# A change to a kernel

A Trainium2 kernel in Tile. Each change is traced through the code before it is run; then its result is given, and at the end why.

## The inputs

The reference program's inputs, by name, type and shape:

~~~text
L0_attn_x: float32 [16, 512, 128]
L0_attn_qkv_w: float32 [128, 128]
L0_attn_temp: float32 [16, 1]
L0_attn_out_w: float32 [128, 128]
L0_attn_out_b: float32 [128]
L0_ffn_W1: float32 [4, 128, 512]
L0_ffn_b1: float32 [4, 512]
L0_ffn_W2: float32 [4, 512, 128]
L0_ffn_b2: float32 [4, 128]
L0_ffn_Wg: float32 [128, 4]
L0_ffn_bg: float32 [4]
L1_attn_w_qkv: float32 [128, 384]
L1_attn_w_proj: float32 [128, 128]
L1_attn_b_proj: float32 [128]
L1_ffn_expert_sel: float32 [32, 128]
L1_ffn_keys: float32 [32, 128, 64]
L1_ffn_values: float32 [32, 64, 128]
~~~

## The kernel

This version passes the check below.

~~~python
from contextlib import ExitStack
import concourse.bass as bass
import concourse.tile as tile
from concourse import mybir
from concourse._compat import with_exitstack
from concourse.masks import make_identity
F32 = mybir.dt.float32
F32R = mybir.dt.float32r
BF16 = mybir.dt.bfloat16
I32 = mybir.dt.int32
AF = mybir.ActivationFunctionType
ALU = mybir.AluOpType
AX = mybir.AxisListType
PSUM = bass.MemoryType.PSUM
DRAM = bass.MemoryType.DRAM
P = 128
NB = 16
T = 4
N = T * P
H = 16
HD = 8
E0, NC0 = 4, 4
E1, NC1 = 32, 16
UE = P // E1
TOPK = 4
LN_EPS = 1e-5
SCALE = HD**-0.5
HR = 3 * HD
KS = 4 * HR
KM = KS + 8
NKZ = 4
VS = 16
BLK = 256
BT = BLK // P
GROUPS = (((0, 4), (4, 10), (10, 16)), ((0, 4), (4, 10), (10, 16)))
XG = 9
GM = max(b - a for k in GROUPS for a, b in k)
MAXBLK = GM * N // BLK + E0 - 1
RING = 5
AHEAD = 1
GATES = 4
STATS = 6
FILL = 1
LEAD_IN = 11
LEAD = 24
BANKS_GELU = {"p1": 3, "p2": 2, "acc": 1, "mi": 2}
BANKS = {"p1": 3, "p2": 3, "acc": 1, "mi": 1}
SHARED = {"pr0": "hs", "pr1": "hh", "onl": "rb", "stage": "hh", "rope": "hl"}
@with_exitstack
def macaron(ctx: ExitStack, tc: tile.TileContext, a: dict, out: bass.AP):
    nc = tc.nc
    vec, act, gps, sync = nc.vector, nc.scalar, nc.gpsimd, nc.sync
    const = ctx.enter_context(tc.tile_pool(name="const", bufs=1))
    work = ctx.enter_context(tc.tile_pool(name="work", bufs=1))
    dram = ctx.enter_context(tc.tile_pool(name="dram", bufs=1, space=DRAM))
    pools = {"work": work, "const": const}
    banks = {}
    def share_psum(**bufs):
        if banks:
            pools["psum_stack"].close()
        stack = pools["psum_stack"] = ctx.enter_context(ExitStack())
        pools["ps"] = stack.enter_context(tc.tile_pool(name="ps", bufs=1, space=PSUM, reuse_waits="tile"))
        banks.update(bufs)
    share_psum(**BANKS_GELU)
    def psum(tag, shape=(P, N), dtype=F32):
        return pools["ps"].tile(list(shape), dtype, tag=tag, name=tag, bufs=banks[tag])
    def sb(tag, shape=(P, N), dtype=F32, bufs=1, pool="work"):
        return pools[pool].tile(list(shape), dtype, tag=SHARED.get(tag, tag), name=tag, bufs=bufs)
    def bc(ap, shape):
        return ap.to_broadcast(list(shape))
    def mm(out_, lhsT, rhs, start, stop):
        nc.tensor.matmul(out_, lhsT=lhsT, rhs=rhs, start=start, stop=stop)
    def mm3(out_, w, xs, start=True, stop=True):
        mm(out_, w[1], xs[0], start, False)
        mm(out_, w[0], xs[1], False, False)
        mm(out_, w[0], xs[0], False, stop)
    x = []
    def load_x(b):
        xb = const.tile([P, T, P], F32, tag=f"x{b}", name=f"x{b}")
        sync.dma_start(out=xb, in_=a["x"][b].rearrange("(p t) d -> p t d", t=T))
        x.append(xb)
    def held(name, shape, src, dtype=F32, pool="const"):
        t = sb(name, shape, dtype, pool=pool)
        sync.dma_start(out=t, in_=src)
        return t
    def split(name, cols, src, pool="const"):
        parts = [sb(name + p, (P, cols), F32R, pool=pool) for p in "hl"]
        for c in range(0, cols, N):
            w = min(N, cols - c)
            st = sb("stage", bufs=RING)[:, :w]
            sync.dma_start(out=st, in_=src[:, c : c + w])
            hi, lo = (p[:, c : c + w] for p in parts)
            act.copy(hi, st)
            vec.tensor_tensor(lo, st, hi, ALU.subtract)
        return parts
    def swap_pool(old, new, side):
        if old:
            stacks[old].close()
        stacks[new] = ctx.enter_context(ExitStack())
        pools[new] = stacks[new].enter_context(
            tc.tile_pool(name=new, bufs=1, side=side, reuse_waits="tile")
        )
    stacks = {}
    swap_pool(None, "lanes", "left")
    swap_pool(None, "early", "right")
    for b in range(*GROUPS[0][0]):
        load_x(b)
    ident = const.tile([P, P], F32, tag="ident", name="ident")
    make_identity(nc, ident)
    identb = const.tile([P, P], BF16, tag="identb", name="identb")
    vec.tensor_copy(identb, ident)
    identr = const.tile([P, P], F32R, tag="identr", name="identr")
    vec.tensor_copy(identr, ident)
    mhalf = const.tile([P, T], F32, tag="mhalf", name="mhalf")
    gps.memset(mhalf, -0.5)
    wg = held("wg", (P, E0), a["wg"])
    bg = held("bg", (P, E0), a["bg"])
    rank = held("rank", (P, E0), a["rank"])
    below = held("below", (P, P), a["below"], BF16)
    ones = held("ones", (P, P), a["ones"], BF16)
    onesf = held("onesf", (P, T * NB), a["onesf"])
    starts = held("starts", (P, MAXBLK), a["starts"])
    b1 = held("b1", (P, NC0, E0), a["b1"])
    b2 = held("b2", (P, E0), a["b2"])
    b2h = const.tile([P, E0], F32, tag="b2h", name="b2h")
    vec.tensor_scalar(b2h, b2, 0.5, None, ALU.mult)
    zero = sb("yrow", (P, BLK), bufs=2, pool="early")
    vec.memset(zero, 0.0)
    nblk = lambda k, g: (GROUPS[k][g][1] - GROUPS[k][g][0]) * N // BLK + E0 - 1
    rows_in, rows_out = [], []
    for g in range(max(len(k) for k in GROUPS)):
        n = max(nblk(k, g) for k in range(2) if g < len(GROUPS[k]))
        rows_in.append(dram.tile([n * BLK, P], F32, tag=f"rin{g}", name=f"rin{g}"))
        rows_out.append(dram.tile([n * BLK, P], F32, tag=f"rout{g}", name=f"rout{g}"))
    def clear(g, lo, hi):
        sync.dma_start(
            out=rows_in[g][lo * BLK : hi * BLK, :].rearrange("(p r) d -> p r d", p=P),
            in_=bc(zero.rearrange("p (r d) -> p r d", d=P)[:, :1, :], (P, (hi - lo) * BLK // P, P)),
        )
    w1s = dram.tile([E0, P, 2, NC0 * P], F32, tag="w1s", name="w1s")
    def stash(e):
        st = sb("stage", bufs=RING)
        sync.dma_start(out=st, in_=a["w1"][e])
        hi = sb("hs", dtype=F32R, bufs=RING)
        act.copy(hi, st)
        lo = sb("hl", dtype=F32R, bufs=RING)
        vec.tensor_tensor(lo, st, hi, ALU.subtract)
        yield
        for i, part in enumerate((hi, lo)):
            sync.dma_start(out=w1s[e, :, i, :], in_=part.bitcast(F32))
    def normed(bs, who, where, eng=None):
        most, *small = {"s": (STATS, F32, 2, "lanes"), "g": (GATES, F32, 2, "early")}.get(who, (1, F32, 2))
        n = len(bs)
        st = sb(who + "st", (P, most, T, 6), *small)
        mv = sb(who + "mv", (P, most, T, 2), *small)
        for i, b in enumerate(bs):
            for t in range(T):
                vec.bn_stats(st[:, i, t, :], x[b][:, t, :])
                vec.bn_aggr(mv[:, i, t, :], st[:, i, t, :])
        rs = sb(who + "rs", (P, most, T), *small)
        vec.tensor_scalar(rs[:, :n, :], mv[:, :n, :, 1], LN_EPS, None, ALU.add)
        gps.tensor_tensor(rs[:, :n, :], rs[:, :n, :], bc(mhalf[:, None, :], (P, n, T)), ALU.pow)
        yield
        xns = []
        for i, b in enumerate(bs):
            tag, bufs, pool = where(i)
            xn = sb(tag, (P, T, P), bufs=bufs, pool=pool)
            for t in range(T):
                (eng or vec).tensor_scalar(
                    xn[:, t, :], x[b][:, t, :], mv[:, i, t, 0:1], rs[:, i, t : t + 1], ALU.subtract, ALU.mult
                )
            xns.append(xn)
        return xns
    def turned(xn, ring="mi"):
        tp = psum(ring, xn.shape)
        for t in range(xn.shape[1]):
            nc.tensor.transpose(tp[:, t, :], xn[:, t, :], ident)
        return tp.rearrange("p t d -> p (t d)")
    def halves(tp, tags, bufs=1, pool="work"):
        xh = sb(tags[0], tp.shape, F32R, bufs, pool)
        act.copy(xh, tp)
        xl = sb(tags[1], tp.shape, F32R, bufs, pool)
        vec.tensor_tensor(xl, tp, xh, ALU.subtract)
        return xh, xl
    def add_back(b, yt, ring="mi"):
        tp = psum(ring, (P, T, P))
        for t in range(T):
            nc.tensor.transpose(tp[:, t, :], yt[:, t * P : (t + 1) * P], ident)
        vec.tensor_tensor(x[b], tp, x[b], ALU.add)
    def abreast(gens):
        gens = list(gens)
        while gens:
            gens = [g for g in gens if next(g, StopIteration) is not StopIteration]
            yield
    def staggered(gens):
        gens, live = list(gens), []
        while gens or live:
            live += gens[:1]
            del gens[:1]
            live = [g for g in live if next(g, StopIteration) is not StopIteration]
            yield
    groups = {}
    rows = {}
    def gates(k, g, bs):
        lo, hi = GROUPS[k][g]
        if bs[0] == lo:
            groups[k, g] = {"oh": sb("oh", (P, T * GM, E0), BF16, bufs=4, pool="early")}
        oh = groups[k, g]["oh"]
        xns = yield from normed(bs, "g", lambda i: ("xg", XG, "early"))
        yield
        yield from abreast(gate(k, b, xn, oh[:, (b - lo) * T : (b - lo + 1) * T, :]) for b, xn in zip(bs, xns))
    def gate(k, b, xn, oh):
        rows[k, b] = xn
        xf = sb("xf", bufs=GATES, pool="early")
        act.copy(xf, turned(xn))
        yield
        lp = psum("mi", (P, T, E0))
        for t in range(T):
            mm(lp[:, t, :], xf[:, t * P : (t + 1) * P], wg, True, True)
        lg = sb("lg0", (P, T, E0), bufs=GATES, pool="early")
        vec.tensor_tensor(lg, lp, bc(bg[:, None, :], (P, T, E0)), ALU.add)
        yield
        mx = sb("mx0", (P, T), bufs=GATES, pool="early")
        vec.tensor_reduce(mx, lg, AX.X, ALU.max)
        eq = sb("eq0", (P, T, E0), bufs=GATES, pool="early")
        vec.tensor_tensor(eq, lg, bc(mx[:, :, None], (P, T, E0)), ALU.is_equal)
        rk = sb("rk0", (P, T, E0), bufs=GATES, pool="early")
        vec.tensor_tensor(rk, eq, bc(rank[:, None, :], (P, T, E0)), ALU.mult)
        mr = sb("mr0", (P, T), bufs=GATES, pool="early")
        vec.tensor_reduce(mr, rk, AX.X, ALU.max)
        vec.tensor_tensor(oh, rk, bc(mr[:, :, None], (P, T, E0)), ALU.is_equal)
    def place(k, g):
        lo, hi = GROUPS[k][g]
        n = (hi - lo) * T
        nb = nblk(k, g)
        oh = groups[k, g]["oh"][:, :n, :]
        flat = oh.rearrange("p n e -> p (n e)")
        cp = psum("mi", (P, 2, n, E0))
        mm(cp[:, 0, :, :].rearrange("p n e -> p (n e)"), ones, flat, True, True)
        mm(cp[:, 1, :, :].rearrange("p n e -> p (n e)"), below, flat, True, True)
        cnt = sb("cnt", (P, T * GM, E0), pool="early")[:, :n, :]
        vec.tensor_copy(cnt, cp[:, 0, :, :])
        off = sb("off", (P, T * GM, E0), pool="early")[:, :n, :]
        vec.tensor_tensor(off, cp[:, 1, :, :], cnt, ALU.subtract)
        cum = sb("cum", (P, E0, T * GM), pool="early")[:, :, :n]
        for e in range(E0):
            vec.tensor_tensor_scan(cum[:, e, :], onesf[:, :n], cnt[:, :, e], 0.0, ALU.mult, ALU.add)
        vec.tensor_tensor(off, off, cum.rearrange("p e n -> p n e"), ALU.add)
        al = sb("al", (P, E0), I32, pool="early")
        vec.tensor_scalar(al, cum[:, :, n - 1], float(BLK - 1), None, ALU.add)
        sh = BLK.bit_length() - 1
        vec.tensor_scalar(al, al, sh, sh, ALU.logical_shift_right, ALU.logical_shift_left)
        alf = sb("alf", (P, E0), pool="early")
        vec.tensor_copy(alf, al)
        st = sb("st", (P, E0), pool="early")
        vec.tensor_tensor_scan(st, onesf[:, :E0], alf, 0.0, ALU.mult, ALU.add)
        vec.tensor_tensor(st, st, alf, ALU.subtract)
        vec.tensor_tensor(off, off, bc(st[:, None, :], (P, n, E0)), ALU.add)
        vec.tensor_tensor(off, off, oh, ALU.mult)
        posf = sb("posf", (P, T * GM), pool="early")[:, :n]
        vec.tensor_reduce(posf, off, AX.X, ALU.add)
        pos = sb("pos", (P, T * GM), I32, bufs=4, pool="early")
        groups[k, g]["placed"] = vec.tensor_copy(pos[:, :n], posf)
        groups[k, g]["pos"] = pos
        ge = sb("ge", (P, MAXBLK, E0), pool="early")[:, :nb, :]
        vec.tensor_tensor(
            ge, bc(starts[:, :nb, None], (P, nb, E0)), bc(st[:, None, :], (P, nb, E0)), ALU.is_ge
        )
        ids = sb("ids", (P, MAXBLK), bufs=2, pool="early")
        vec.tensor_reduce(ids[:, :nb], ge, AX.X, ALU.add)
        idi = sb("idi", (P, MAXBLK), I32, bufs=4, pool="early")
        vec.tensor_scalar(idi[:, :nb], ids[:, :nb], -1.0, None, ALU.add)
        groups[k, g]["ids"] = idi
        vec.tensor_tensor(ge[:, :, : E0 - 1], ge[:, :, : E0 - 1], ge[:, :, 1:], ALU.subtract)
        bp = sb("bp", (P, MAXBLK, NC0 + 1, E0), pool="early")[:, :nb, :, :]
        for c in range(NC0):
            vec.tensor_tensor(bp[:, :, c, :], ge, bc(b1[:, None, c, :], (P, nb, E0)), ALU.mult)
        vec.tensor_tensor(bp[:, :, NC0, :], ge, bc(b2h[:, None, :], (P, nb, E0)), ALU.mult)
        bias = sb("bias", (P, MAXBLK, NC0 + 1), bufs=4, pool="early")
        vec.tensor_reduce(bias[:, :nb, :], bp, AX.X, ALU.add)
        groups[k, g]["bias"] = bias
    def scatter(k, g):
        lo, hi = GROUPS[k][g]
        pos = groups[k, g]["pos"]
        key = f"scatter{k}{g}"
        for b in range(lo, hi):
            for t in range(T):
                i = (b - lo) * T + t
                ins = gps.indirect_dma_start(
                    out=rows_in[g][:, :],
                    out_offset=bass.IndirectOffsetOnAxis(ap=pos[:, i : i + 1], axis=0),
                    in_=rows[k, b][:, t, :],
                    in_offset=None,
                ).ins
                if i:
                    tc.declare_no_dep(ins, group=key, reason="no two tokens have the same position")
                tc.add_to_no_dep_group(key, ins)
                yield
    def load_block(k, g, j):
        e = nc.values_load(
            groups[k, g]["ids"][0:1, j : j + 1],
            engines=[mybir.EngineType.SP],
            min_val=0,
            max_val=E0 - 1,
            skip_runtime_bounds_check_because="it counts which of the E0 experts start by then, less one",
        )
        xb = sb("xb", (P, BT, P), bufs=AHEAD + 1, pool="early")
        groups[k, g]["load"] = sync.dma_start(
            out=xb, in_=rows_in[g][j * BLK : (j + 1) * BLK, :].rearrange("(p t) d -> p t d", t=BT)
        )
        w1 = sb("bw1", (P, 2, NC0 * P), F32R, bufs=AHEAD + 1, pool="early")
        sync.dma_start(out=w1.bitcast(F32), in_=w1s[bass.ds(e, 1)].rearrange("o p k n -> p (o k) n"))
        w2 = sb("bw2", (P, NC0 * P), bufs=AHEAD + 1, pool="early")
        sync.dma_start(out=w2, in_=a["w2"][bass.ds(e, 1)].rearrange("o p n -> p (o n)"))
        return halves(turned(xb, "p2"), ("bxh", "bxl"), AHEAD + 1, "early"), (w1[:, 0, :], w1[:, 1, :]), w2
    def block(k, g, j, xs, w1, w2):
        bias = groups[k, g]["bias"]
        acc = psum("acc", (P, BLK))
        for c in range(NC0):
            hp = psum("p1", (P, BLK))
            mm3(hp, [m[:, c * P : (c + 1) * P] for m in w1], xs)
            hs = sb("hs", (P, BLK), bufs=RING)
            act.activation(hs, hp, AF.Gelu, bias=bias[:, j, c : c + 1])
            mm(acc, w2[:, c * P : (c + 1) * P], hs, c == 0, c == NC0 - 1)
        yt = sb("ysT", (P, BT, P), bufs=2, pool="early")
        act.activation(
            yt.rearrange("p t d -> p (t d)"), acc, AF.Identity, bias=bias[:, j, NC0 : NC0 + 1], scale=0.5
        )
        yr = sb("yrow", (P, BT, P), bufs=2, pool="early")
        vec.tensor_copy(yr, turned(yt, "p2").rearrange("p (t d) -> p t d", t=BT))
        sync.dma_start(out=rows_out[g][j * BLK : (j + 1) * BLK, :].rearrange("(p t) d -> p t d", t=BT), in_=yr)
    def blocks(k, g, due=()):
        n = nblk(k, g)
        due = list(due)
        for j in range(n + AHEAD):
            if len(due) <= j < n:
                due.append(load_block(k, g, j))
            if j >= AHEAD:
                block(k, g, j - AHEAD, *due.pop(0))
    def gather(k, g, b):
        pos = groups[k, g]["pos"]
        for t in range(T):
            i = (b - GROUPS[k][g][0]) * T + t
            gps.indirect_dma_start(
                out=x[b][:, t, :],
                out_offset=None,
                in_=rows_out[g][: nblk(k, g) * BLK, :],
                in_offset=bass.IndirectOffsetOnAxis(ap=pos[:, i : i + 1], axis=0),
                compute_op=ALU.add,
            )
    def stats(bs):
        xns = yield from normed(bs, "s", lambda i: lane_ring(i, 0))
        yield
        yield from abreast(stat(*c) for c in zip(bs, xns, range(STATS)))
    def lane_ring(lane, i):
        if lane < 2:
            return f"s{i}", 2, "work"
        if lane < 4:
            return ("hh", "hl")[lane - 2], RING, "work"
        return f"f{lane}{i}", 1, "lanes"
    def stat(b, xn, lane):
        def buf(tag, shape=(P, N), dtype=F32):
            if tag in ("s0", "s1", "s2", "s3", "s4"):
                ring, bufs, pool = lane_ring(lane, int(tag[1]))
                return sb(ring, shape, dtype, bufs, pool)
            return sb(tag, shape, dtype, STATS, "lanes")
        tp = turned(xn)
        xh = buf("s1", dtype=F32R)
        act.copy(xh, tp)
        xl = buf("s2", dtype=F32R)
        vec.tensor_tensor(xl, tp, xh, ALU.subtract)
        xs = (xh, xl)
        yield
        wp = psum("mi")
        mm3(wp, wtok, xs)
        wsq = buf("s4")
        ss = buf("ss", (P, 1))
        act.activation(wsq, wp, AF.Square, accum_out=ss)
        w = buf("s3")
        vec.tensor_copy(w, wp)
        yield
        rn = buf("rn", (P, 1))
        vec.tensor_scalar(rn, ss, 1e-24, None, ALU.max)
        vec.reciprocal(rn, rn)
        hn = buf("hn", (P, H))
        vec.tensor_scalar(hn, headt, rn, None, ALU.mult)
        yield
        sp = psum("mi", (P, T, H))
        for t in range(T):
            mm(sp[:, t, :], wsq[:, t * P : (t + 1) * P], hn, True, True)
        mx = buf("mxs", (P, T))
        vec.tensor_reduce(mx, sp, AX.X, ALU.max)
        ex = buf("exs", (P, T, H))
        vec.tensor_tensor(ex, sp, bc(mx[:, :, None], (P, T, H)), ALU.subtract)
        act.activation(ex, ex, AF.Exp)
        yield
        den = buf("dens", (P, T))
        vec.tensor_reduce(den, ex, AX.X, ALU.add)
        rden = buf("rdens", (P, T))
        vec.reciprocal(rden, den)
        pi = buf("pi", (P, T, H))
        vec.tensor_tensor(pi, ex, bc(rden[:, :, None], (P, T, H)), ALU.mult)
        pix = buf("s0", (P, T * H, HD))
        vec.tensor_copy(pix, bc(pi.rearrange("p t h -> p (t h)")[:, :, None], (P, T * H, HD)))
        yield
        tp = turned(pix.rearrange("p (t h) d -> p t (h d)", t=T))
        pit = buf("s2")
        spi = buf("spi", (P, 1))
        act.activation(pit, tp, AF.Copy, accum_out=spi)
        prod = buf("s1")
        dr = buf("dr", (P, 1))
        vec.scalar_tensor_tensor(prod, pit, 1.0, wsq, ALU.mult, ALU.mult, accum_out=dr)
        rp = buf("rp", (P, 1))
        vec.tensor_scalar(rp, spi, 1e-8, None, ALU.add)
        vec.reciprocal(rp, rp)
        at = buf("at", (P, 1))
        vec.tensor_scalar(at, dr, rp, 1.0, ALU.mult, ALU.add)
        vec.reciprocal(at, at)
        ot = buf("s4")
        vec.scalar_tensor_tensor(ot, w, at, pit, ALU.mult, ALU.mult)
        yield
        yp = psum("mi")
        mm(yp, wout, ot, True, True)
        yt = buf("s1")
        act.activation(yt, yp, AF.Identity, bias=bout, scale=-1.0)
        yield
        add_back(b, yt)
    relu_in = {}
    def relu_prep(b):
        (xn,) = yield from normed((b,), "r", lambda i: ("s0", 2, "work"))
        yield
        tp = turned(xn)
        xs = halves(tp, ("s1", "s2"), 2)
        xf = sb("s4", bufs=2)
        act.copy(xf, tp)
        yield
        lp = psum("mi", (P, T, E1))
        for t in range(T):
            mm(lp[:, t, :], xf[:, t * P : (t + 1) * P], wsel, True, True)
        g = sb("g", (P, T, E1 + TOPK))
        vec.memset(g[:, :, E1:], -1.0)
        act.activation(g[:, :, :E1], lp, AF.Sigmoid)
        yield
        top = sb("top", (P, T, 8))
        rest = sb("rest", (P, T, E1 + TOPK))
        for t in range(T):
            vec.max(top[:, t, :], g[:, t, :E1])
        vec.memset(top[:, :, TOPK:], -1.0)
        yield
        for t in range(T):
            vec.match_replace(rest[:, t, :], top[:, t, :], g[:, t, :], 0.0)
        yield
        gf = sb("gf", (P, T, E1))
        vec.tensor_tensor(gf, g[:, :, :E1], rest[:, :, :E1], ALU.subtract)
        gs = sb("gs", (P, T, 3, E1), BF16)
        vec.tensor_copy(gs[:, :, 0, :], gf)
        vec.tensor_tensor(gf, gf, gs[:, :, 0, :], ALU.subtract)
        vec.tensor_copy(gs[:, :, 1, :], gf)
        vec.tensor_tensor(gs[:, :, 2, :], gf, gs[:, :, 1, :], ALU.subtract)
        yield
        tp = psum("mi", (3 * E1, N), BF16)
        for t in range(T):
            nc.tensor.transpose(tp[:, t * P : (t + 1) * P], gs[:, t, :, :].rearrange("p k e -> p (k e)"), identb)
        gt = sb("gt", (3 * E1, N), BF16)
        act.copy(gt, tp)
        yield
        gp = psum("mi")
        mm(gp, sel1, gt, True, True)
        gate_ = sb("s3", bufs=2)
        act.copy(gate_, gp)
        relu_in[b] = (xs, gate_)
    def relu(b, hurried):
        xs, gate_ = relu_in.pop(b)
        acc = psum("acc")
        for c in range(NC1):
            hp = psum("p1")
            mm3(hp, [w[:, c * P : (c + 1) * P] for w in keys], xs)
            hg = sb("hs", bufs=RING)
            vec.scalar_tensor_tensor(hg, hp, 0.0, gate_, ALU.max, ALU.mult)
            hh = sb("hh", dtype=F32R, bufs=RING)
            act.copy(hh, hg)
            hl = sb("hl", dtype=F32R, bufs=RING)
            (vec if hurried or c % 4 == 3 else gps).tensor_tensor(hl, hg, hh, ALU.subtract)
            mm3(acc, [w[:, c * P : (c + 1) * P] for w in vals], (hh, hl), c == 0, c == NC1 - 1)
            yield
        yt = sb("yt", bufs=2)
        act.activation(yt, acc, AF.Copy, scale=0.5)
        add_back(b, yt, "p2")
    def store(b):
        sync.dma_start(out=out[b].rearrange("(p t) d -> p t d", t=T), in_=x[b])
    pads = {}
    def make_pads():
        swap_pool("early", "late", "right")
        late = pools["late"]
        pat = late.tile([P, 4], F32, tag="pat", name="pat")
        sync.dma_start(out=pat, in_=a["pat"])
        for i in range(2):
            t = late.tile([P, T, H + 1, VS], F32, tag=f"v{i}", name=f"v{i}")
            gps.memset(t, 0.0)
            gps.memset(t[:, :, :, HD : HD + 1], 1.0)
            pads[f"v{i}"] = t
            yield
        for i in range(NKZ):
            for j in range(4):
                t = late.tile([KM, N], F32R, tag=f"kz{i}{j}", name=f"kz{i}{j}")
                gps.memset(t[:KS, :].bitcast(F32), 0.0)
                vec.tensor_copy(t[KS:KM, :], bc(pat[KS:KM, j : j + 1], (KM - KS, N)))
                pads[f"kz{i}{j}"] = t
                yield
    ready = {}
    def attn_prep(b):
        (xn,) = yield from normed((b,), "a", lambda i: ("s0", 2, "work"), eng=gps)
        yield
        xs = halves(turned(xn), ("s4", "s0"), 2)
        yield
        d = ready[b] = {}
        for n in ("q", "k"):
            t12 = []
            for part, tab in ((n, wts["cos"]), (n + "s", wts["sin"])):
                pp = psum("mi")
                mm3(pp, wts[part], xs)
                t = sb("rope", bufs=RING)
                vec.tensor_tensor(t, pp, tab, ALU.mult)
                t12.append(t)
                yield
            f = t12[0]
            gps.tensor_tensor(f, f, t12[1], ALU.add)
            h = sb("qkh", dtype=F32R, bufs=2, pool="late")
            act.copy(h, f)
            lo = sb("qkl", dtype=F32R, pool="late")
            gps.tensor_tensor(lo, f, h, ALU.subtract)
            dt = dram.tile([H, HR, N], F32, tag=f"{n}d", name=f"{n}d", bufs=2)
            for i, s in enumerate((h, h, lo) if n == "q" else (h, lo, h)):
                gps.dma_start(out=dt[:, i * HD : (i + 1) * HD, :], in_=s.bitcast(F32))
            d[n] = dt
            yield
        vp = pads[f"v{b % 2}"]
        wv = wts["v"]
        vps = psum("mi", (P, T, P))
        for t in range(T):
            tok = slice(t * P, (t + 1) * P)
            mm(vps[:, t, :], xs[1][:, tok], wv[0], True, False)
            mm(vps[:, t, :], xs[0][:, tok], wv[1], False, False)
            mm(vps[:, t, :], xs[0][:, tok], wv[0], False, True)
        for t in range(T):
            act.copy(vp[:, t, :H, :HD], vps[:, t, :].rearrange("p (h d) -> p h d", d=HD))
    units = {}
    def load_unit(u):
        b, g = divmod(u, 4)
        d = ready[b]
        qt = sb("qt", (KM, N), F32R, bufs=NKZ, pool="late")
        sync.dma_start(out=qt[:KS, :].bitcast(F32), in_=d["q"][4 * g : 4 * g + 4].rearrange("h r n -> (h r) n"))
        kz = []
        for j in range(4):
            t = pads[f"kz{u % NKZ}{j}"]
            sync.dma_start(out=t[HR * j : HR * (j + 1), :].bitcast(F32), in_=d["k"][4 * g + j])
            kz.append(t)
        units[u] = qt, kz
    def maxima(u):
        qt, kz = units[u]
        mneg = sb("mneg", (P, T, 4), bufs=3, pool="late")
        for t in range(T):
            for j in range(4):
                sp = psum("p1")
                mm(sp, qt[:KS, t * P : (t + 1) * P], kz[j][:KS, :], True, True)
                vec.tensor_reduce(mneg[:, t, j : j + 1], sp, AX.X, ALU.max, negate=True)
                if t < T - 1 or j < 3:
                    yield
        mh = sb("mh", (P, T, 4, 2), F32R, bufs=3, pool="late")
        vec.tensor_copy(mh[:, :, :, 0], mneg)
        vec.tensor_tensor(mh[:, :, :, 1], mneg, mh[:, :, :, 0], ALU.subtract)
        tp = psum("mi", (8, N), F32R)
        for t in range(T):
            nc.tensor.transpose(tp[:, t * P : (t + 1) * P], mh[:, t, :, :].rearrange("p j k -> p (j k)"), identr)
        act.copy(qt[KS:KM, :], tp)
        yield
    behind = []
    accs = {}
    def score(u, kt, j):
        qt, kz = units[u]
        sp = psum("p2")
        mm(sp, kz[j][:KM, kt * P : (kt + 1) * P], qt[:KM, :], True, True)
        pr = sb(f"pr{kt % 2}", bufs=RING)
        act.activation(pr, sp, AF.Exp, scale=SCALE)
        behind.append((u, kt, j, pr))
    def products(od):
        four = behind[:4]
        del behind[:4]
        u, kt = four[0][:2]
        b, g = divmod(u, 4)
        if kt == 0:
            accs[u] = psum("acc")
        acc = accs[u]
        with tc.manual_schedule(engines={mybir.EngineType.PE}):
            for *_, j, pr in reversed(four):
                vh = pads[f"v{b % 2}"][:, kt, 4 * g + j : 4 * g + j + 2, :].rearrange("p h d -> p (h d)")
                mm(acc[32 * j : 32 * j + 32, :], vh, pr, kt == 0, kt == T - 1)
        if kt == T - 1:
            os = sb("os", bufs=2, pool="late")
            act.copy(os, accs.pop(u))
            act.dma_start(out=od[b][g], in_=os)
    def attn_end(b, od):
        rows_ = od.rearrange("g (j r) n -> (g j) r n", r=32)
        ov = sb("ov", pool="late")
        gps.dma_start(out=ov, in_=rows_[:, :HD, :])
        den = sb("den", (P, N // HD), pool="late")
        gps.dma_start(out=den, in_=rows_[:, HD, :].rearrange("h (c w) -> h c w", c=HD))
        vec.reciprocal(den, den)
        rd = dram.tile([H, N], F32, tag="rd", name="rd", bufs=2)
        gps.dma_start(out=rd.rearrange("h (c w) -> h c w", c=HD), in_=den)
        rb = sb("rb", pool="late")
        gps.dma_start(out=rb, in_=bc(rd[:, None, :], (H, HD, N)))
        gps.tensor_tensor(ov, ov, rb, ALU.mult)
        oh = sb("onh", dtype=F32R, pool="late")
        act.copy(oh, ov)
        ol = sb("onl", dtype=F32R, pool="late")
        gps.tensor_tensor(ol, ov, oh, ALU.subtract)
        yield
        yp = psum("mi")
        mm3(yp, wts["proj"], (oh, ol))
        yt = sb("yt", bufs=2)
        act.activation(yt, yp, AF.Identity, bias=wts["bproj"])
        yield
        add_back(b, yt)
    def run(gen):
        for _ in gen:
            pass
    def abreast_of(group, most):
        lo, hi = group
        n = -(-(hi - lo) // most)
        cuts = [lo + (hi - lo) * i // n for i in range(n + 1)]
        return [range(p, q) for p, q in zip(cuts, cuts[1:])]
    def relus(hurried=0, after=None, beside=(), from_=0):
        beside = iter(beside)
        run(relu_prep(0))
        yield
        for b in range(NB):
            prep = relu_prep(b + 1) if b + 1 < NB else iter(())
            for _ in relu(b, b < hurried):
                next(prep, None)
                if b >= from_:
                    next(beside, None)
            run(prep)
            if after:
                after(b)
            yield
        run(beside)
    nk = [len(k) for k in GROUPS]
    run(abreast(gates(0, 0, (b,)) for b in range(*GROUPS[0][0])))
    place(0, 0)
    clear(0, 0, rows_in[0].shape[0] // BLK)
    run(scatter(0, 0))
    hold = ExitStack()
    hold.enter_context(tc.issue_after(groups[0, 0]["placed"].ins))
    stashed = [stash(e) for e in range(E0)]
    for gen in stashed:
        next(gen)
    for b in range(GROUPS[0][0][1], NB):
        load_x(b)
    run(abreast(stashed))
    due = [load_block(0, 0, 0)]
    with tc.issue_after(groups[0, 0]["load"].ins):
        for g in range(1, len(rows_in)):
            clear(g, 0, rows_in[g].shape[0] // BLK)
    wtok = split("wtok", P, a["wtok"])
    temp = held("temp", (P, H), a["temp"])
    heads = held("heads", (P, H), a["heads"])
    headt = const.tile([P, H], F32, tag="headt", name="headt")
    vec.tensor_tensor(headt, heads, temp, ALU.mult)
    wout = held("wout", (P, P), a["wout"])
    bout = held("bout", (P, 1), a["bout"])
    wsel = held("wsel", (P, E1), a["wsel"])
    sel1 = held("sel1", (3 * E1, P), a["sel1"], BF16)
    def gathered(k, g):
        for b in range(*GROUPS[k][g]):
            gather(k, g, b)
    carry = []
    for g in range(1, nk[0]):
        for bs in abreast_of(GROUPS[0][g], GATES):
            run(abreast([gates(0, g, bs)] + carry))
            carry = []
        place(0, g)
        carry = [scatter(0, g)]
    hold.close()
    for g in range(nk[0]):
        if g == nk[0] - 1:
            run(abreast(carry))
            carry = []
        blocks(0, g, due)
        due = ()
        last = None
        for bs in abreast_of(GROUPS[0][g], STATS):
            for b in bs:
                gather(0, g, b)
            run(abreast([stats(bs)] + carry + ([gates(1, g, last)] if last else [])))
            carry, last = [], bs
        for bs in abreast_of((last[0], last[-1] + 1), GATES):
            run(gates(1, g, bs))
        place(1, g)
        carry = [scatter(1, g)]
    run(abreast(carry))
    swap_pool("lanes", "weights", "left")
    keys = split("keys", NC1 * P, a["keys"], pool="weights")
    vals = split("vals", NC1 * P, a["vals"], pool="weights")
    nu, ns = 4 * NB, 64 * NB
    agenda = {}
    wts = {}
    ods = {}
    maxs = (s for u in range(nu) for s in maxima(u))
    taken = 0
    loaded = 0
    def spread(gen, steps):
        for s in steps:
            agenda.setdefault(s, []).append(gen)
    def load_to(n):
        nonlocal loaded
        while loaded < min(n, nu):
            load_unit(loaded)
            loaded += 1
    def take(n):
        nonlocal taken
        while taken < min(n, ns):
            next(maxs, None)
            taken += 1
    def lead_in():
        yield from make_pads()
        for n in ("q", "qs", "k", "ks", "v", "proj"):
            wts[n] = split("w" + n, P, a["w" + n], pool="late")
            yield
        for n, shape in (("bproj", (P, 1)), ("cos", (P, N)), ("sin", (P, N))):
            wts[n] = held(n, shape, a[n], pool="late")
        for b in range(1, NB):
            spread(attn_prep(b), [64 * b - 100 + 4 * i for i in range(9)] + [64 * b - 48])
        for _ in attn_prep(0):
            yield
            yield
        for s in sorted(k for k in agenda if k < 0):
            for gen in agenda[s]:
                next(gen, None)
            yield
        load_to(NKZ - 1)
        yield
        for n in range(0, LEAD, 2):
            take(n + 2)
            yield
    first = relus(FILL, beside=lead_in(), from_=LEAD_IN)
    for g in range(nk[1]):
        if g == nk[1] - 1:
            next(first)
        blocks(1, g)
        if g == nk[1] - 1:
            share_psum(**BANKS)
            for _ in range(FILL):
                next(first)
        gathered(1, g)
    run(first)
    for s in range(ns):
        u, n = divmod(s, 16)
        if s % 64 == 0:
            ods[s // 64] = dram.tile([4, P, N], F32, tag="od", name="od", bufs=2)
        score(u, *divmod(n, 4))
        for gen in agenda.get(s, ()):
            next(gen, None)
        if n == 2:
            load_to(u + NKZ)
        take(s + 1 + LEAD)
        if len(behind) > 7:
            products(ods)
            if (s - 7) % 64 == 60:
                spread(attn_end((s - 7) // 64, ods[(s - 7) // 64]), (s + 1, s + 25, s + 28))
        if s == ns - 48:
            second = relus(after=store)
            next(second)
    while behind:
        products(ods)
    end = attn_end(NB - 1, ods[NB - 1])
    next(end)
    for s in sorted(k for k in agenda if k >= ns):
        for gen in agenda[s]:
            next(gen, None)
    next(second)
    run(end)
    run(second)
def _constants():
    import ml_dtypes
    import numpy as np
    f = np.float32
    inv = f(1.0) / f(10000.0) ** (np.arange(0, HD, 2, dtype=f) / f(HD)) * f(3.0)
    ang = np.arange(N, dtype=f)[:, None] * inv[None, :]
    tabs = []
    for v, sign in ((np.cos(ang), 1.0), (np.sin(ang), -1.0)):
        v = v.astype(f).reshape(P, T, HD // 2, 1) * np.array([sign, 1.0], f)
        v = v.reshape(P, T, HD).transpose(2, 1, 0).reshape(HD, N)
        tabs.append(np.tile(v, (H, 1)))
    sel1 = np.zeros((3, E1, P), f)
    for e in range(E1):
        sel1[:, e, e * UE : (e + 1) * UE] = 1.0
    heads = np.zeros((P, H), f)
    heads[np.arange(P), np.arange(P) // HD] = 1.0
    pat = np.zeros((P, 4), f)
    for j in range(4):
        pat[KS + 2 * j : KS + 2 * j + 2, j] = 1.0
    return {
        "cos": tabs[0],
        "sin": tabs[1],
        "below": np.triu(np.ones((P, P), f), 1).astype(ml_dtypes.bfloat16),
        "ones": np.ones((P, P), ml_dtypes.bfloat16),
        "onesf": np.ones((P, T * NB), f),
        "starts": np.tile(np.arange(MAXBLK, dtype=f) * BLK, (P, 1)),
        "sel1": sel1.reshape(3 * E1, P).astype(ml_dtypes.bfloat16),
        "heads": heads,
        "pat": pat,
        "rank": np.tile(np.arange(E0, 0, -1, dtype=f), (P, 1)),
    }
def kernel(**inputs):
    import numpy as np
    import concourse.bacc as bacc
    from concourse.bass_utils import run_bass_kernel_spmd
    v = {k: np.asarray(t) for k, t in inputs.items()}
    wqkv = v["L1_attn_w_qkv"].reshape(P, 3, P)
    swapped = wqkv.reshape(P, 3, P // 2, 2)[:, :, :, ::-1].reshape(P, 3, P)
    laid = {
        "x": v["L0_attn_x"],
        "wtok": v["L0_attn_qkv_w"].T,
        "temp": np.broadcast_to(v["L0_attn_temp"].reshape(1, H), (P, H)),
        "wout": v["L0_attn_out_w"].T,
        "bout": v["L0_attn_out_b"].reshape(P, 1),
        "w1": v["L0_ffn_W1"],
        "b1": v["L0_ffn_b1"].reshape(E0, NC0, P).transpose(2, 1, 0),
        "w2": v["L0_ffn_W2"].reshape(E0, NC0, P, P).transpose(0, 2, 1, 3).reshape(E0, P, NC0 * P),
        "b2": v["L0_ffn_b2"].T,
        "wg": v["L0_ffn_Wg"],
        "bg": np.broadcast_to(v["L0_ffn_bg"].reshape(1, E0), (P, E0)),
        "wq": wqkv[:, 0],
        "wqs": swapped[:, 0],
        "wk": wqkv[:, 1],
        "wks": swapped[:, 1],
        "wv": wqkv[:, 2],
        "wproj": v["L1_attn_w_proj"],
        "bproj": v["L1_attn_b_proj"].reshape(P, 1),
        "wsel": v["L1_ffn_expert_sel"].T,
        "keys": v["L1_ffn_keys"].reshape(E1, P, NC1, UE).transpose(1, 2, 0, 3).reshape(P, NC1 * P),
        "vals": v["L1_ffn_values"].reshape(E1, NC1, UE, P).transpose(0, 2, 1, 3).reshape(P, NC1 * P),
        **_constants(),
    }
    nc = bacc.Bacc("TRN2", target_bir_lowering=False, num_devices=1)
    arrays, aps = {}, {}
    for name, t in laid.items():
        t = np.ascontiguousarray(t)
        arrays[f"in_{name}"] = t
        aps[name] = nc.dram_tensor(f"in_{name}", t.shape, mybir.dt.from_np(t.dtype), kind="ExternalInput").ap()
    out = nc.dram_tensor("out", (NB, N, P), F32, kind="ExternalOutput").ap()
    with tile.TileContext(nc, schedule_with_timeline_sim=True) as tc:
        macaron(tc, aps, out)
    r = run_bass_kernel_spmd(nc, [arrays], core_ids=[0])
    return r.results[0]["out"]
~~~

## The check

Each version is built for the chip and then run in the instruction-level simulator with its race detector on. The run must end, and the outputs must be finite and agree with the reference within bounds. A version can fail by a data race, a semaphore race, a deadlock, NaN or inf, wrong values, a read of memory that it has not written, or a refusal by the build. The simulator fills memory that was never written with NaN and refuses most reads of bytes that still belong to an earlier tile. Tile gives a tile its slot at its first write; tiles of one tag take their slots in the order in which the code first writes them, while other ready work may be reordered; a deadlock over slots is found when the kernel is built. The race detector takes semaphore waits and drains, with what follows from them, as order. Queue order serves between TensorE's matmuls and transposes, except in the row-tile case below; on another engine it does not order a compute instruction's write after an earlier compute instruction's read, whatever the distance. It also counts as data races, when nothing orders them, two engines on one PSUM bank and 32-partition quadrant, reads included; two matmuls from different row tiles of one tiling mode into one bank and quadrant; and two Pool instructions in which different Q7 cores both read or both write the same 16 partitions, the cores being counted from each operand's start partition. A wait on an engine's compute instruction covers its earlier compute instructions. Most reads of SBUF or PSUM bytes last written under another tensor's name are refused, padding included.

## Change 1, to the kernel above

~~~diff
--- before.py
+++ after.py
@@ -37,7 +37,9 @@
 GM = max(b - a for k in GROUPS for a, b in k)
 MAXBLK = GM * N // BLK + E0 - 1
 RING = 5
-AHEAD = 1
+AHEAD = 2
+CLEAR = 3
+PAIR = 1
 GATES = 4
 STATS = 6
 FILL = 1
@@ -137,21 +139,16 @@
             out=rows_in[g][lo * BLK : hi * BLK, :].rearrange("(p r) d -> p r d", p=P),
             in_=bc(zero.rearrange("p (r d) -> p r d", d=P)[:, :1, :], (P, (hi - lo) * BLK // P, P)),
         )
-    w1s = dram.tile([E0, P, 2, NC0 * P], F32, tag="w1s", name="w1s")
+    w1s = sb("w1s", (P, E0, 2, NC0 * P), F32R, pool="early")
     def stash(e):
         st = sb("stage", bufs=RING)
         sync.dma_start(out=st, in_=a["w1"][e])
-        hi = sb("hs", dtype=F32R, bufs=RING)
-        act.copy(hi, st)
-        lo = sb("hl", dtype=F32R, bufs=RING)
-        vec.tensor_tensor(lo, st, hi, ALU.subtract)
-        yield
-        for i, part in enumerate((hi, lo)):
-            sync.dma_start(out=w1s[e, :, i, :], in_=part.bitcast(F32))
+        act.copy(w1s[:, e, 0, :], st)
+        vec.tensor_tensor(w1s[:, e, 1, :], st, w1s[:, e, 0, :], ALU.subtract)
     def normed(bs, who, where, eng=None):
-        most, *small = {"s": (STATS, F32, 2, "lanes"), "g": (GATES, F32, 2, "early")}.get(who, (1, F32, 2))
+        most, *small = {"s": (PAIR, F32, 4, "lanes"), "g": (GATES, F32, 3, "early")}.get(who, (1, F32, 2))
         n = len(bs)
-        st = sb(who + "st", (P, most, T, 6), *small)
+        st = sb(who + "st", (P, most, T, 6), F32, 1, *small[2:])
         mv = sb(who + "mv", (P, most, T, 2), *small)
         for i, b in enumerate(bs):
             for t in range(T):
@@ -208,8 +205,8 @@
         oh = groups[k, g]["oh"]
         xns = yield from normed(bs, "g", lambda i: ("xg", XG, "early"))
         yield
-        yield from abreast(gate(k, b, xn, oh[:, (b - lo) * T : (b - lo + 1) * T, :]) for b, xn in zip(bs, xns))
-    def gate(k, b, xn, oh):
+        yield from abreast(gate(k, g, b, xn, oh[:, (b - lo) * T : (b - lo + 1) * T, :]) for b, xn in zip(bs, xns))
+    def gate(k, g, b, xn, oh):
         rows[k, b] = xn
         xf = sb("xf", bufs=GATES, pool="early")
         act.copy(xf, turned(xn))
@@ -228,7 +225,8 @@
         vec.tensor_tensor(rk, eq, bc(rank[:, None, :], (P, T, E0)), ALU.mult)
         mr = sb("mr0", (P, T), bufs=GATES, pool="early")
         vec.tensor_reduce(mr, rk, AX.X, ALU.max)
-        vec.tensor_tensor(oh, rk, bc(mr[:, :, None], (P, T, E0)), ALU.is_equal)
+        ins = vec.tensor_tensor(oh, rk, bc(mr[:, :, None], (P, T, E0)), ALU.is_equal)
+        groups[k, g].setdefault("chosen", []).append(ins)
     def place(k, g):
         lo, hi = GROUPS[k][g]
         n = (hi - lo) * T
@@ -309,7 +307,9 @@
             out=xb, in_=rows_in[g][j * BLK : (j + 1) * BLK, :].rearrange("(p t) d -> p t d", t=BT)
         )
         w1 = sb("bw1", (P, 2, NC0 * P), F32R, bufs=AHEAD + 1, pool="early")
-        sync.dma_start(out=w1.bitcast(F32), in_=w1s[bass.ds(e, 1)].rearrange("o p k n -> p (o k) n"))
+        sync.dma_start(
+            out=w1.bitcast(F32), in_=w1s.bitcast(F32)[:, bass.ds(e, 1), :, :].rearrange("p o k n -> p (o k) n")
+        )
         w2 = sb("bw2", (P, NC0 * P), bufs=AHEAD + 1, pool="early")
         sync.dma_start(out=w2, in_=a["w2"][bass.ds(e, 1)].rearrange("o p n -> p (o n)"))
         return halves(turned(xb, "p2"), ("bxh", "bxl"), AHEAD + 1, "early"), (w1[:, 0, :], w1[:, 1, :]), w2
@@ -329,14 +329,18 @@
         yr = sb("yrow", (P, BT, P), bufs=2, pool="early")
         vec.tensor_copy(yr, turned(yt, "p2").rearrange("p (t d) -> p t d", t=BT))
         sync.dma_start(out=rows_out[g][j * BLK : (j + 1) * BLK, :].rearrange("(p t) d -> p t d", t=BT), in_=yr)
-    def blocks(k, g, due=()):
+    def blocks(k, g, beside=()):
         n = nblk(k, g)
-        due = list(due)
+        due = []
+        beside = iter(beside)
         for j in range(n + AHEAD):
-            if len(due) <= j < n:
+            if j < n:
                 due.append(load_block(k, g, j))
+                with tc.issue_after(groups[k, g]["load"].ins):
+                    next(beside, None)
             if j >= AHEAD:
                 block(k, g, j - AHEAD, *due.pop(0))
+        run(beside)
     def gather(k, g, b):
         pos = groups[k, g]["pos"]
         for t in range(T):
@@ -348,10 +352,11 @@
                 in_offset=bass.IndirectOffsetOnAxis(ap=pos[:, i : i + 1], axis=0),
                 compute_op=ALU.add,
             )
-    def stats(bs):
-        xns = yield from normed(bs, "s", lambda i: lane_ring(i, 0))
-        yield
-        yield from abreast(stat(*c) for c in zip(bs, xns, range(STATS)))
+    def stats(g, bs, first):
+        xns = yield from normed(bs, "s", lambda i: lane_ring(first + i, 0))
+        yield
+        yield from abreast(stat(*c) for c in zip(bs, xns, range(first, STATS)))
+        yield from gates(1, g, bs)
     def lane_ring(lane, i):
         if lane < 2:
             return f"s{i}", 2, "work"
@@ -648,20 +653,20 @@
     nk = [len(k) for k in GROUPS]
     run(abreast(gates(0, 0, (b,)) for b in range(*GROUPS[0][0])))
     place(0, 0)
-    clear(0, 0, rows_in[0].shape[0] // BLK)
-    run(scatter(0, 0))
-    hold = ExitStack()
-    hold.enter_context(tc.issue_after(groups[0, 0]["placed"].ins))
-    stashed = [stash(e) for e in range(E0)]
-    for gen in stashed:
-        next(gen)
     for b in range(GROUPS[0][0][1], NB):
         load_x(b)
-    run(abreast(stashed))
-    due = [load_block(0, 0, 0)]
-    with tc.issue_after(groups[0, 0]["load"].ins):
-        for g in range(1, len(rows_in)):
-            clear(g, 0, rows_in[g].shape[0] // BLK)
+    clear(0, 0, rows_in[0].shape[0] // BLK)
+    ahead = [gates(0, 1, bs) for bs in abreast_of(GROUPS[0][1], GATES)]
+    for i, gen in enumerate(ahead):
+        with tc.issue_after(groups[0, 0]["chosen"][1].ins if i == 0 else groups[0, 0]["placed"].ins):
+            next(gen)
+    run(scatter(0, 0))
+    with tc.issue_after(groups[0, 0]["placed"].ins):
+        for e in range(E0):
+            stash(e)
+        for gen in ahead:
+            run(gen)
+    place(0, 1)
     wtok = split("wtok", P, a["wtok"])
     temp = held("temp", (P, H), a["temp"])
     heads = held("heads", (P, H), a["heads"])
@@ -674,28 +679,24 @@
     def gathered(k, g):
         for b in range(*GROUPS[k][g]):
             gather(k, g, b)
-    carry = []
-    for g in range(1, nk[0]):
-        for bs in abreast_of(GROUPS[0][g], GATES):
-            run(abreast([gates(0, g, bs)] + carry))
-            carry = []
-        place(0, g)
-        carry = [scatter(0, g)]
-    hold.close()
+    blocks(0, 0, beside=(clear(g, j, min(j + CLEAR, n)) for g in (1, 2) for n in (rows_in[g].shape[0] // BLK,) for j in range(0, n, CLEAR)))
+    run(scatter(0, 1))
+    for bs in abreast_of(GROUPS[0][2], GATES):
+        run(gates(0, 2, bs))
+    place(0, 2)
+    carry = [scatter(0, 2)]
     for g in range(nk[0]):
         if g == nk[0] - 1:
             run(abreast(carry))
             carry = []
-        blocks(0, g, due)
-        due = ()
-        last = None
+        if g:
+            blocks(0, g)
         for bs in abreast_of(GROUPS[0][g], STATS):
             for b in bs:
                 gather(0, g, b)
-            run(abreast([stats(bs)] + carry + ([gates(1, g, last)] if last else [])))
-            carry, last = [], bs
-        for bs in abreast_of((last[0], last[-1] + 1), GATES):
-            run(gates(1, g, bs))
+            run(abreast(carry))
+            carry = []
+            run(abreast(stats(g, bs[i : i + PAIR], i) for i in range(0, len(bs), PAIR)))
         place(1, g)
         carry = [scatter(1, g)]
     run(abreast(carry))
~~~

### Trace

1. Hunks in order.
- `AHEAD` 1→2, so `xb`, `bw1`, `bw2`, `bxh`, `bxl` get 3 slots; `CLEAR = 3`, `PAIR = 1`.
- `w1s` moves from DRAM to an SBUF tile (P,4,2,512) F32R in `early`; `stash` writes it directly.
- `normed`: "s" statistics are one batch wide with 4 slots, "g" get 3 slots, `st` gets 1.
- `gate` records its last instruction in `chosen`.
- `load_block` reads `w1s` with `bass.ds(e, 1)` on dim 1.
- `blocks` steps a `beside` iterator after each load.
- `stats` takes a lane offset and ends with `gates(1, g, bs)`.
- Prologue: group (0,1) gates start early, loads move up, clears of `rows_in[1]` and `rows_in[2]` go inside `blocks(0, 0)`.
- Main loop: one `stats` generator per batch, `carry` run to its end first.

2. Does SBUF hold the growth? Bytes per partition. `w1s` is 4·2·512·4 = 16384. One more slot each: `xb` 1024, `bw1` 4096, `bw2` 2048, `bxh` 1024, `bxl` 1024, total 9216. `gst` falls from 768 to 384 and `sst` from 1152 to 96. Net growth in `early` is about 25 KiB.
- const: `x` 32 KiB, the rest about 6 KiB.
- work: `hs`, `hh`, `hl` 30 KiB, `s0`..`s4` 20 KiB, `yt` 4, relu tiles about 4.5: about 59 KiB.
- early before: `xg` 18, `xf` 8, `yrow` and `ysT` 4, block tiles 18, small tiles about 6: about 54 KiB; now about 79.
- `weights` (keys and vals, 4·8 KiB = 32 KiB) lives beside `early` during `blocks(1, g)`; `lanes` before it is 20 KiB plus about 8.
The peak is about 38+59+79+32 = 208 KiB. The Trainium skill, "SBUF — State Buffer", puts the usable size near 208 KiB after the descriptor scratch. This needs bytes.

3. Byte sum, small tiles rounded up to 32.
- const: x 32768; ident 512, identb 256, identr 512, mhalf/wg/bg/rank/b2/b2h 192, below 256, ones 256, onesf 256, starts 64, b1 64, wtok 1024, temp/heads/headt 192, wout 512, bout 32, wsel 128, sel1 256: 37280.
- work: 30720+20480+4096 = 55296; g 576, rest 576, top 128, gf 512, gs 768, gt 1024; r and a statistics: st now 96 each, mv 64, rs 64 each, 448: 59328.
- early: yrow 2048, ysT 2048, xg 18432, xf 8192, w1s 16384, xb 3072, bw1 12288, bw2 6144, bxh/bxl 6144 = 74752; gst 384, gmv 384, grs 192, oh 768, lg0/eq0/rk0 768, mx0/mr0 256, cnt/off/cum 1152, al/alf/st 96, posf 96, pos 384, ge 256, ids 128, idi 256, bp 1216, bias 1280 = 7616; total 82368.
- weights 32768.
Sum: 211744, against about 208 KiB. It fits by about 1,200 bytes. With `lanes` instead: 20480 plus exs and pi 3072 plus hn 384 and about 2500 more, which is smaller. The exact carve-out is not printed; on the stated figure the space closes, narrowly.

4. Is the register-indexed read of `w1s` legal? `w1s.bitcast(F32)[:, bass.ds(e, 1), :, :]` keeps partitions in dim 0 and offsets e·4096 bytes along the row, e in 0..3, ending at 16384 at most. Both sides are F32 on the SP queue, so no cast is asked. The Trainium skill does not say whether the builder accepts a register offset on an SBUF source. All four `stash(e)` calls write both halves before the first `load_block`, so every expert's bytes exist under the name `w1s`.

5. Do the clears finish before the scatters? `nblk(0,0)` = 4·512/256+3 = 11; `rows_in[1]` and `rows_in[2]` have 15 blocks. `range(0,15,3)` gives 5 clears each, 10 items over 11 loads: (0,3)…(12,15). Each covers 6 rows per partition. `scatter(0, 1)` is traced after `blocks(0, 0)`, and `declare_no_dep` only releases the scatter group, so the write-after-write on the clears stays.

6. Does `zero` block the `yrow` ring? `zero` holds one of 2 slots until the tenth clear, at j=9. Block 0's `yr` takes the other slot; block 1's `yr` needs either block 0's store or `zero`'s release. If slots rotate strictly, block 1 needs `zero` freed, which needs the clear issued after load 9, whose `xb` slot needs earlier `turned(xb)` and whose `halves` ring (3 slots) needs blocks consumed. Load 9's `xb` needs transpose 6 only, but `bxh` 6 needs block 3's `mm3` matmuls; block 3's `acc` needs `yt` 2, whose `ysT` slot needs block 0's transpose. Block 3's `acc` is free after `yt` 2; yet `turned(yt 1)` holds a `p2` bank until `yr` 1 is written. Under strict rotation this stalls before load 9. Tile allocates from a free pool of the tag, so `yr` 1 reuses the slot that block 0's store releases, and the stores wait on nothing later. The ring runs on one slot until j=9.

7. Does the `xg` ring of 9 close in the prologue? Batches 0–3 take 4 slots and are freed by `scatter(0, 0)`, which is traced before the `ahead` generators write `xn`. Batches 4–9 take 6 and are freed by `scatter(0, 1)`, which needs the five clears placed after loads 0–4. Batches 10–15 are written after that in the trace. No cycle forms.

8. `xg` in the main loop. g=0: `carry` is now run to its end before `stats`, so `scatter(0, 2)` frees 10–15 first; `gates(1,0)` writes 4. g=1: `scatter(1,0)` runs, then 6 are written. g=2: `scatter(1,1)` runs first and overwrites `rows_in[1]` after `blocks(0,1)` read it. At most 6 tiles wait at once.

9. Six `stats` abreast with 4-slot rings. `smv` and `srs`: lanes 0–5 write in step 1, and the readers (`xn`) come in step 2. Lane 4's `smv` needs the `xn` of one of lanes 0–3 written; lane 0's needs only lane 0's `srs` and an `s0` slot. The scheduler may issue that ready work first. `sst` with one slot is released by `bn_aggr`.
The same holds for `gmv` (3 slots), with `xg` free, and for `xf`, `lg0` (4 slots): lane 4's `xf` waits on lane 0's `lp` matmuls. Those need a `mi` bank, of 2, first written in code order: lane 4's and lane 5's `turned(xn)` precede lane 0's `lp`.

10. Following that to the end. All six lanes have equal length, so `gate` step 1 runs for lanes 0..5 in one round: `act.copy(xf, turned(xn))`, then `yield`. `mi` order: tp0…tp5, then lp0…lp5. tp0–tp3 are released by copies into `xf` 0–3, filling `bufs=GATES` = 4. tp4 and tp5 then take both banks (`"mi": 2`). Their copies need an `xf` slot, released only by `mm(lp[:, t, :], xf[...], wg, ...)`. lp0 needs a `mi` bank, behind tp4 and tp5, and both are held. The cycle is closed. The old code cut gates by `abreast_of(..., GATES)` into 3+3; `abreast_of((4,10), STATS)` gives one range of 6. Group 0 has 4 lanes and passes; group 1 does not.

11. Remaining: `oh` is created by lane 0 (`bs[0] == lo`) before other lanes read it; `chosen[1]` exists after four gates; lanes 2–3 keep three live tiles in rings of 5.

12. Ranking. The `xf`/`mi` cycle at g=1 is certain on every schedule and should be found at build. A space refusal (about 1,200 bytes spare) or a refusal of the dynamic SBUF read could come first but neither follows from the printed lines. The forecast is a slot deadlock.

Verdict before the run: it deadlocks (chance of passing: 6 in 100).

### Result

The version deadlocked.

~~~text
DeadlockException: Deadlock detected!
Tile g_8368 (needed by I-8369, InstMemset from kernel.py::446) is waiting for a slot of tag 'g' (without tag= or offset=, a tile's tag is its name) of pool 'work' (bufs=1); all of that tag's slots are held by g_7450.
Tile xf_3898 (needed by I-3904, InstTensorCopy from kernel.py::212) is waiting for a slot of tag 'xf' (without tag= or offset=, a tile's tag is its name) of pool 'early' (bufs=4); all of that tag's slots are held by xf_3870, xf_3877, xf_3884, xf_3891.
Tile mi_3912 (needed by I-3913, InstMatmult from kernel.py::74) is waiting for a slot of tag 'mi' (without tag= or offset=, a tile's tag is its name) of pool 'ps' (bufs=2); all of that tag's slots are held by mi_3899, mi_3906.
Tile rmv_8651 (needed by I-8653, InstBNStatsAggregate from kernel.py::156) is waiting for a slot of tag 'rmv' (without tag= or offset=, a tile's tag is its name) of pool 'work' (bufs=2); all of that tag's slots are held by rmv_7417, rmv_8296.
Tile rst_8933 (needed by I-8935, InstBNStats from kernel.py::155) is waiting for a slot of tag 'rst' (without tag= or offset=, a tile's tag is its name) of pool 'work' (bufs=1); all of that tag's slots are held by rst_8650.
If the tiles on a line above must be live at the same time, raise bufs= for their tag or give some of them another tag.
  line 854, in kernel: with tile.TileContext(nc, schedule_with_timeline_sim=True) as tc:
~~~

## Trying a fix

Step 10 found it: tile `xf_3898` waits behind four held `xf` slots, while `mi_3912`, lane 0's `lp`, waits behind `mi_3899` and `mi_3906`, the transposes of lanes 4 and 5. Lane 0's logits must precede lane 4's `xf`; the unused helper `staggered` supplies that order without more slots.

~~~diff
--- before.py
+++ after.py
@@ -697,5 +697,5 @@
             run(abreast(carry))
             carry = []
-            run(abreast(stats(g, bs[i : i + PAIR], i) for i in range(0, len(bs), PAIR)))
+            run(staggered(stats(g, bs[i : i + PAIR], i) for i in range(0, len(bs), PAIR)))
         place(1, g)
         carry = [scatter(1, g)]
~~~

Each lane now starts one round after its predecessor, older lanes first. Lane 0's `lp` is therefore written before the `xf` of lanes 2 to 5, about two `xf` tiles are live at once, and every `mi` tile is consumed in its own step. The `smv` ring of 4 and `gmv` ring of 3 also hold at most two. No bytes are added. The register-indexed read of `w1s` remains an untested risk. Chance of passing: 77 in 100.

The patched version passed the check.

The run confirms the cure, in the check only, since the patched version was not run on a chip. All six lanes, the ring sizes and SBUF `w1s` stay; what goes is tracing the lanes' equal steps side by side. The forecast's "about two `xf` tiles" is loose: within a round lane 0's `lp` precedes even lane 1's `xf`, so the trace needs one at a time. The prologue's `gates`, in 3s and 4s, need no such mend.

## Why change 1 failed

The deciding rule is the check's: tiles of one tag are first written in the order in which the code writes them. A free bank therefore goes to the next tile in code order, even when a later tile of that tag is the one whose matmuls would free an `xf` slot.

Before the change, `abreast_of(..., GATES)` protected the same `gate` lines: it cut six batches into 3+3, within four slots.

On a chip. The build stops while the instructions are being ordered, so no program exists and nothing reaches a chip.

The trace in hindsight. The forecast was right, and step 10 decided it. Step 7 holds: `next(gen)` stops at the first `yield` of `normed`, before any `xn` is written. Step 11 undercounts: when `prod` is written, `w`, `wsq`, `pit` and `prod` are live, four tiles and not three; a ring of 5 still holds them.

Step 3 rested on an approximate limit of 208 KiB and step 4 left open whether the builder takes the read. The patched version adds no bytes and keeps `w1s` in SBUF with its `bass.ds(e, 1)` read, so the build and the simulator accept both. Step 6 rested on free-pool allocation, which the printed code does not show; the patched version keeps `zero` and the clears and builds, so no `yrow` cycle exists. The trace named no second fault, and the run showed none.

To carry over. When a change makes the code write more tiles of a tag before the instructions that free them, count the live tiles against its `bufs`. Where they exceed it, check whether an instruction that frees a slot needs a tile of another tag, in SBUF or PSUM, whose slots go first to tiles that wait for that slot.
